# A change to a kernel

A Trainium2 kernel in raw Bass. Each change is traced through the code before it is run; then its result is given, and at the end why.

## The inputs

From the reference program:

~~~python
kernel_name = 'mk_xattn_ffn_d2_seqx_r8_54e696'
~~~

The reference program's inputs, by name, type and shape:

~~~text
x: float32 [32, 128, 128]
ctx_1024: float32 [32, 128, 128]
L0_xattn_w_q: float32 [128, 128]
L0_xattn_b_q: float32 [128]
L0_xattn_w_k: float32 [128, 128]
L0_xattn_b_k: float32 [128]
L0_xattn_w_v: float32 [128, 128]
L0_xattn_b_v: float32 [128]
L0_xattn_w_o: float32 [128, 128]
L0_xattn_b_o: float32 [128]
L0_ffn_gate_w: float32 [8, 128]
L0_ffn_expert_w: float32 [8, 128, 128]
L1_xattn_Wq: float32 [128, 128]
L1_xattn_bq: float32 [128]
L1_xattn_Wk: float32 [128, 128]
L1_xattn_bk: float32 [128]
L1_xattn_Wv: float32 [128, 128]
L1_xattn_bv: float32 [128]
L1_xattn_Wo: float32 [128, 128]
L1_xattn_bo: float32 [128]
L1_ffn_router_w: float32 [128, 8]
L1_ffn_gate_proj: float32 [8, 128, 352]
L1_ffn_up_proj: float32 [8, 128, 352]
L1_ffn_down_proj: float32 [8, 352, 128]
~~~

## The kernel

This version passes the check below. Parts that the changes do not touch are left out, as marked.

~~~python
from contextlib import ExitStack
import concourse.bass as bass
from concourse import mybir
ALU = mybir.AluOpType
ACT = mybir.ActivationFunctionType
AX_X = mybir.AxisListType.X
F32 = mybir.dt.float32
BF16 = mybir.dt.bfloat16
FP16 = mybir.dt.float16
I32 = mybir.dt.int32
B = 32
T = 128
# ... lines 13 to 23 left out
HALF = 64
# ... lines 25 to 36 left out
SPARE = 2 * B * T
NEG = -1e30
EPS = 1e-5
def earlier(count):
    return max(count, 0) if isinstance(count, int) else count
class Group:
    def __init__(self, turn, p):
        self.turn, self.p, self.n = turn, p, turn * 2 + p
    def after(self):
        return Group(self.turn, 1) if self.p == 0 else Group(self.turn + 1, 0)
    def before(self):
        return Group(self.turn, 0) if self.p == 1 else Group(self.turn - 1, 1)
class Seq:
    def __init__(self, g, b):
        self.g, self.b, self.m, self.p, self.turn = g, b, g.n * G + b, b % 2, g.n * (G // 2) + b // 2
    def ahead(self, k):
        if 0 <= self.b + k < G:
            return Seq(self.g, self.b + k)
        return Seq(self.g.after(), self.b + k - G) if k > 0 else Seq(self.g.before(), self.b + k + G)
def all_groups(eng, body, count=NG):
    for n in range(count):
        body(Group(n // 2, n % 2))
def middle_groups(eng, body, count=NG):
    for n in range(1, count - 1):
        body(Group(n // 2, n % 2))
def seq(n):
    return 0 <= n < B
class Batch:
    def __init__(self, i, start, count):
        self.i, self.p, self.start, self.count, self.last = i, i % ROWS, start, count, start + count - 1
        self.halves = count // G
        self.halves_before = start // G
        self.sent_before = 0
    def applies(self, b):
        return self.last + 5 + b // G
    def turns(self, h):
        return self.last + 6 + h
    def scores(self):
        return self.last + 5 + self.halves
    def counts(self):
        return self.scores() + 2
    def moves(self, b):
        return self.counts() + 1 + b
def batches(counts):
    out, start, sent = [], 0, [0] * ROWS
    for i, c in enumerate(counts):
        out.append(Batch(i, start, c))
        out[i].sent_before = sent[i % ROWS]
        sent[i % ROWS] += SENT * c
        start += c
    return out
SENT = 16 * 2
BMAX = 4
ROWS = 3
BATCHES = batches((BMAX,) * (B // BMAX))
WEIGHTS_IN = 16 * (3 + len(FCH))
FIRST, LAST = Group(0, 0), Group(NG // 2 - 1, 1)
NQ = SLOTS // G
LAST_TILES = Group(NQ // 2 - 1, 1)
def build(nc, a, out):
    ctx = ExitStack()
    in_use = []
    def sem(name):
        in_use.append(nc.alloc_semaphore(name=name))
        return in_use[-1]
    def clear_semaphores():
        nc.clear_and_free_semaphores(in_use)
        nc.all_engine_barrier()
        in_use.clear()
    def scratch(name, shape, dt):
        return nc.dram_tensor(name, shape, dt, kind="Internal").ap()
    with ctx:
        def sb(name, shape, dt=F32, to=ctx):
            return to.enter_context(nc.sbuf_tensor(name, shape, dt))
        banks = ctx.enter_context(nc.psum_tensor("bank", [128, 8 * 512], F32))
        bank = [banks[:, i * 512:(i + 1) * 512] for i in range(8)]
        q_parts = scratch("q_parts", (NG, 3, DH, H, GT), BF16)
        k_parts = scratch("k_parts", (2, NG, 3, DH, H, GT), BF16)
        sorted_in = scratch("sorted_in", (E * LIST + E * T, ROW), F32)
        results = scratch("results", (SPARE + 2 * T, D), F32)
        ident = sb("ident", [128, 128])
        ident4 = sb("ident4", [128, 4, 128], BF16)
        future = sb("future", [128, 128], BF16)
        earlier_tokens = sb("earlier_tokens", [128, 128], BF16)
        all_tokens = sb("all_tokens", [128, 128], BF16)
        tile_no_i, tile_no = sb("tile_no_i", [128, SLOTS], I32), sb("tile_no", [128, SLOTS])
        wq = [sb(f"wq{l}", [128, D]) for l in range(2)]
        wk = [sb(f"wk{l}", [128, D]) for l in range(2)]
        wv = [sb(f"wv{l}", [128, D]) for l in range(2)]
        wo = [sb(f"wo{l}", [128, D]) for l in range(2)]
        bq = [sb(f"bq{l}", [128, 1]) for l in range(2)]
        bk = [sb(f"bk{l}", [128, 1]) for l in range(2)]
        bv = [sb(f"bv{l}", [128, D]) for l in range(2)]
        bo = [sb(f"bo{l}", [128, D]) for l in range(2)]
        expert0_w = sb("expert0_w", [128, E, D])
        gate0_w = sb("gate0_w", [128, E])
        x_res = sb("x_res", [128, B, D])
        minus_half, epsilon = sb("minus_half", [128, G]), sb("epsilon", [128, G])
        pool_cell, dve_cell = sb("pool_cell", [128, NC]), sb("dve_cell", [128, 1])
        rank = sb("expert_rank", [128, G, E])
        odd_slot = sb("odd_slot", [128, G])
        padding = sb("padding", [128, 1, ROW])
        gate_w, up_w, down_w = sb("gate_w", [128, E, F]), sb("up_w", [128, E, F]), sb("down_w", [128, E, len(FCH), D])
        router_w = sb("router_w", [128, E])
        tile_expert, tile_row = sb("tile_expert", [128, SLOTS], I32), sb("tile_row", [128, SLOTS], I32)
        weights_in = nc.alloc_semaphore(name="weights_in")
        pick = sb("pick", [128, H2, T], BF16)
        attn = ExitStack()
        qq = [sb(f"qq{p}", [128, H2, GT], BF16, attn) for p in range(QK_BUFS)]
        kk = [sb(f"kk{p}", [128, H2, GT], BF16, attn) for p in range(QK_BUFS)]
        values = [sb(f"values{l}", [128, B, H, VW], to=attn) for l in range(2)]
        early_in = [nc.alloc_semaphore(name=f"early_in{l}") for l in range(2)]
        def load_side(eng, l, g, side, signal):
            tile, src, runs = (qq, q_parts[g], RUNS) if side == "q" else (kk, k_parts[l][g], K_RUNS)
            for slot, part, count in runs:
                by_half = src[part:part + count].rearrange("c d (a i) t -> a (c d) i t", a=2)
                for s in range(2):
                    row = s * HALF + slot * DH
                    eng.dma_start(tile[g % QK_BUFS][row:row + count * DH], by_half[s]).then_inc(signal, 16)
        def store_parts(eng, to, tile, signal):
            eng.dma_start(to.rearrange("c d h t -> (d h) c t"), tile[:]).then_inc(signal, 16)
        def prepare():
            loaded, zeroed = sem("p_loaded"), sem("p_zeroed")
            turned, kept, made, counted = sem("p_turned"), sem("p_kept"), sem("p_made"), sem("p_counted")
            picked = sem("p_picked")
            with ExitStack() as own, nc.Block() as block:
                w_raw = [sb(f"w_raw{i}", [128, D], to=own) for i in range(4)]
                qk_raw = [sb(f"qk_raw{i}", [128, D], to=own) for i in range(2)]
                e_raw = sb("e_raw", [128, E, D], to=own)
                g_raw = sb("g_raw", [E, D], to=own)
                loads = [(w_raw[i][:], a[n]) for i, n in enumerate(
                    ("L0_xattn_w_q", "L0_xattn_w_k", "L0_xattn_w_v", "L0_xattn_w_o"))]
                loads += [(g_raw[:], a["L0_ffn_gate_w"]),
                          (e_raw[:], a["L0_ffn_expert_w"].rearrange("e f h -> f e h")),
                          (qk_raw[0][:], a["L1_xattn_Wq"]), (qk_raw[1][:], a["L1_xattn_Wk"]),
                          (wv[1][:], a["L1_xattn_Wv"]), (wo[1][:], a["L1_xattn_Wo"])]
                for l, pre in enumerate(("L0_xattn_b_", "L1_xattn_b")):
                    loads += [(bq[l][:], a[pre + "q"].rearrange("(h d) -> d h", d=DH)),
                              (bk[l][:], a[pre + "k"].rearrange("(h d) -> d h", d=DH)),
                              (bv[l][:], a[pre + "v"].partition_broadcast(128)),
                              (bo[l][:], a[pre + "o"].partition_broadcast(128))]
                @block.sync
                def _(sp):
                    for to, src in loads:
                        sp.dma_start(to, src, allow_slow_non_contiguous=True).then_inc(loaded, 16)
                    sp.wait_ge(loaded, 16 * len(loads))
                @block.gpsimd
                def _(pool):
                    pool.memset(ident[:], 0.0).then_inc(zeroed, 1)
                    pool.memset(ident4[:], 0.0).then_inc(zeroed, 1)
                    pool.memset(future[:], 0.0).then_inc(zeroed, 1)
                    pool.memset(pick[:], 0.0).then_inc(zeroed, 1)
                    pool.memset(earlier_tokens[:], 1.0).then_inc(zeroed, 1)
                    pool.memset(all_tokens[:], 1.0)
                    pool.iota(tile_no_i[:], pattern=[[1, SLOTS]], base=0, channel_multiplier=0).then_inc(counted, 1)
                    pool.memset(minus_half[:], -0.5).then_inc(made, 1)
                    pool.memset(epsilon[:], EPS)
                    for t in range(G):
                        pool.memset(odd_slot[:, t:t + 1], float(t % 2 * T))
                    pool.memset(pool_cell[:], 0.0)
                    for e in range(E):
                        pool.memset(rank[:, :, e], float(E - e))
                    pool.memset(padding[:], 0.0).then_inc(zeroed, 1)
                    pool.wait_ge(zeroed, 6)
                    pool.iota(padding[:, :, ROW - 1:ROW].bitcast(I32), pattern=[[1, 1], [1, 1]], base=SPARE,
                              channel_multiplier=1)
                    pool.affine_select(out=ident[:], in_=ident[:], compare_op=ALU.not_equal, fill=1.0, base=0,
                                       pattern=[[-1, 128]], channel_multiplier=1).then_inc(made, 1)
                    pool.affine_select(out=ident4[:], in_=ident4[:], compare_op=ALU.not_equal, fill=1.0, base=0,
                                       pattern=[[0, 4], [-1, 128]], channel_multiplier=1).then_inc(made, 1)
                    pool.affine_select(out=future[:], in_=future[:], compare_op=ALU.is_ge, fill=NEG, base=0,
                                       pattern=[[1, 128]], channel_multiplier=-1).then_inc(made, 1)
                    pool.affine_select(out=earlier_tokens[:], in_=earlier_tokens[:], compare_op=ALU.is_gt, fill=0.0,
                                       base=0, pattern=[[1, 128]], channel_multiplier=-1)
                    for i in range(4):
                        if i:
                            pool.wait_ge(picked, i)
                        pool.affine_select(out=pick[:], in_=pick[:], compare_op=ALU.not_equal, fill=1.0,
                                           base=-(i // 2 * HALF + i % 2 * H2), pattern=[[-1, H2], [0, T]],
                                           channel_multiplier=1).then_inc(picked, 1)
                    for l in range(2):
                        pool.memset(values[l][:, :, :, DH:VW], 1.0)
                @block.tensor
                def _(pe):
                    pe.wait_ge(loaded, 16 * len(loads))
                    pe.wait_ge(made, 4)
                    for i in range(4):
                        pe.transpose(bank[0][:, i * D:(i + 1) * D], w_raw[i][:], ident[:])
                    for e in range(E):
                        pe.transpose(bank[1 + e // 4][:, e % 4 * D:(e % 4 + 1) * D], e_raw[:, e, :], ident[:])
                    pe.transpose(bank[3][:, 0:E], g_raw[:], ident[0:E, 0:E]).then_inc(turned, 1)
                @block.vector
                def _(dve):
                    dve.wait_ge(counted, 1)
                    dve.tensor_copy(tile_no[:], tile_no_i[:])
                    dve.wait_ge(loaded, 16 * len(loads))
                    for i, w in enumerate((wq, wk)):
                        dve.tensor_copy(w[1][:].rearrange("p (d h) -> p d h", d=DH),
                                        qk_raw[i][:].rearrange("p (h d) -> p d h", d=DH))
                    dve.wait_ge(turned, 1)
                    for i, w in enumerate((wq, wk)):
                        dve.tensor_copy(w[0][:].rearrange("p (d h) -> p d h", d=DH),
                                        bank[0][:, i * D:(i + 1) * D].rearrange("p (h d) -> p d h", d=DH))
                    for i, w in enumerate((wv, wo)):
                        dve.tensor_copy(w[0][:], bank[0][:, (i + 2) * D:(i + 3) * D])
                    for c in range(2):
                        dve.tensor_copy(expert0_w[:, 4 * c:4 * c + 4, :], bank[1 + c][:].rearrange("p (e d) -> p e d", e=4))
                    dve.tensor_copy(gate0_w[:], bank[3][:, 0:E]).then_inc(kept, 1)
        def row_stats(dve, g, src, ln):
            for t in range(G):
                last = dve.bn_stats(ln.stats[g.p][:, t, :], src[:, t, :])
            last.then_inc(ln.stats_s, 1)
            dve.wait_ge(ln.stats_s, g.n + 1)
            dve.memset(dve_cell[:], 0.0)
            for t in range(G):
                last = dve.bn_aggr(ln.mv[g.p][:, t, :], ln.stats[g.p][:, t, :])
            last.then_inc(ln.mv_s, 1)
        def row_rstd(pool, g, ln):
            pool.wait_ge(ln.mv_s, g.n + 1)
            pool.tensor_tensor(ln.veps[g.p][:], ln.mv[g.p][:, :, 1], epsilon[:], ALU.add).then_inc(ln.veps_s, 1)
            pool.wait_ge(ln.veps_s, g.n + 1)
            pool.tensor_tensor(ln.rstd[g.p][:], ln.veps[g.p][:], minus_half[:], ALU.pow).then_inc(ln.rstd_s, 1)
        def row_apply(dve, g, src, ln):
            dve.wait_ge(ln.rstd_s, g.n + 1)
            for t in range(G):
                last = dve.tensor_scalar(ln.xn[g.p][:, t, :], src[:, t, :], ln.mv[g.p][:, t, 0:1],
                                         ln.rstd[g.p][:, t:t + 1], ALU.subtract, ALU.mult)
            last.then_inc(ln.xn_s, 1)
        class Norm:
            def __init__(self, name, own):
                two = lambda k, shape: [sb(f"{name}_{k}{p}", shape, to=own) for p in range(2)]
                self.stats, self.mv = two("stats", [128, G, 6]), two("mv", [128, G, 2])
                self.veps, self.rstd, self.xn = two("veps", [128, G]), two("rstd", [128, G]), two("xn", [128, G, D])
                self.stats_s, self.mv_s, self.veps_s, self.rstd_s, self.xn_s = (
                    sem(f"{name}_{k}") for k in ("stats", "mv", "veps", "rstd", "xn"))
        def rows(x, g):
            return x[bass.ds(g.n * G, G)].rearrange("b t d -> t b d")
        def project():
            KEYS = 2
            x_in, c_in = [sem(f"pj_x_in{p}") for p in range(2)], [sem(f"pj_c_in{p}") for p in range(2)]
            c_turned, x_turned, c_kept, x_kept = sem("pj_c_turned"), sem("pj_x_turned"), sem("pj_c_kept"), sem("pj_x_kept")
            kq_ps, v_ps = sem("pj_kq_ps"), sem("pj_v_ps")
            part0, rest0, part1, part2, v_sum = (sem(f"pj_{k}") for k in ("part0", "rest0", "part1", "part2", "v_sum"))
            kq_out = [[sem(f"pj_kq_out{p}{i}") for i in range(3)] for p in range(2)]
            with ExitStack() as own, nc.Block() as block:
# ... lines 282 to 285 left out
                rest = [sb(f"pj_rest{i}", [128, GT], to=own) for i in range(3)]
# ... lines 287 to 293 left out
                def _(sp):
                    def load(g):
                        sp.wait_ge(c_turned, earlier(g.n - 1))
                        sp.dma_start(c_g[g.p][:], rows(a["ctx_1024"], g)).then_inc(c_in[g.p], 16)
                        sp.wait_ge(ln.stats_s, earlier(g.n - 1))
                        sp.dma_start(x_of(g), rows(a["x"], g)).then_inc(x_in[g.p], 16)
                    def store(g):
                        for i, (_, _, to) in enumerate(items):
                            sp.wait_ge(part2, g.n * 3 + i + 1)
                            store_parts(sp, to[g.n], parts[g.p][i], kq_out[g.p][i])
                    def early(g):
                        for i, side in ((0, "k"), (2, "q")):
                            sp.wait_ge(kq_out[g % 2][i], STORED * (g // 2 + 1))
                            load_side(sp, 0, g, side, early_in[0])
# ... lines 308 to 316 left out
                    for s in kq_out[0] + kq_out[1]:
                        sp.wait_ge(s, STORED * (NG // 2))
                @block.tensor
                def _(pe):
                    def turn(g):
                        pe.wait_ge(c_in[g.p], g.turn * 16 + 16)
# ... lines 323 to 346 left out
                    def body(g):
                        turn(g.after())
                        products(g)
                    turn(FIRST)
# ... lines 351 to 354 left out
                def _(act):
# ... lines 356 to 362 left out
                    def first_parts(g):
                        for i, (_, b, _) in enumerate(items):
                            act.wait_ge(kq_ps, g.n * 3 + i + 1)
                            act.wait_ge(kq_out[g.p][i], earlier(g.turn * STORED))
# ... lines 367 to 381 left out
                def _(dve):
                    def stats(g):
                        dve.wait_ge(x_in[g.p], g.turn * 16 + 16)
# ... lines 385 to 415 left out
                def _(pool):
                    def cut(g, i):
                        pool.wait_ge(part1, g.n * 3 + i + 1)
                        pool.wait_ge(kq_out[g.p][i], earlier(g.turn * STORED))
                        pool.tensor_tensor(part(g, i, 2), rest[i][:], part(g, i, 1), ALU.subtract
                                           ).then_inc(part2, 1)
                    def bias(g):
                        pool.wait_ge(ln.xn_s, g.n + 1)
                        pool.tensor_tensor(x_of(g), x_of(g), bo[0][:].unsqueeze(1).broadcast_to([128, G, D]), ALU.add)
                    row_rstd(pool, FIRST, ln)
                    row_rstd(pool, FIRST.after(), ln)
                    for n in range(NG):
                        g = Group(n // 2, n % 2)
                        if n + 2 < NG:
                            row_rstd(pool, g.after().after(), ln)
                        for i in range(3):
                            cut(g, i)
                        bias(g)
        def attention(l):
            causal = l == 1
            scale = DH ** -0.5
            s = lambda name: sem(f"a{l}_{name}")
            qk_in = [s(f"qk_in{p}") for p in range(QK_BUFS)]
            s_ps, max_s, hi_s, split_s, mt_ps, mt_s = s("s_ps"), s("max"), s("hi"), s("split"), s("mt_ps"), s("mt")
            st_ps, exp_s, masked_s, pv_s = s("st_ps"), s("exp"), s("masked"), s("pv")
            ot_s, ot_ps, rec_s, norm_s, on_ps, on_s = s("ot"), s("ot_ps"), s("rec"), s("norm"), s("on_ps"), s("on")
            y_ps, y_s, zero_s = s("y_ps"), s("y"), s("zero")
            cleared = s("cleared")
            PAIRS = NC // 2
            ST = 2 if causal else 3
            END = B + 3
            with ExitStack() as own, nc.Block() as block:
                neg_max = [sb(f"nm{l}{p}", [128, H], to=own) for p in range(2)]
                max_parts = [sb(f"mp{l}{p}", [128, 2, HALF], BF16, own) for p in range(2)]
                max_t = [sb(f"mt{l}{p}", [128, T], BF16, own) for p in range(3)]
                probs_pair = [sb(f"pr{l}{u}", [128, 2 * C4 * T], to=own) for u in range(PAIRS)]
                probs = [probs_pair[c // 2][:, c % 2 * C4 * T:(c % 2 + 1) * C4 * T] for c in range(NC)]
                o_t = [sb(f"ot{l}{p}", [128, C4 * T], to=own) for p in range(2)]
                rec = [sb(f"rc{l}{p}", [128, H], to=own) for p in range(2)]
                o_n = [sb(f"on{l}{p}", [128, D], to=own) for p in range(2)]
                o_nt = [sb(f"ont{l}{p}", [128, T], to=own) for p in range(2)]
                s_pair, st_bank, o_bank, ot_bank, m_bank = banks[:, 0:1024], bank[2:2 + ST], bank[5], bank[6], bank[7]
                max_bank = m_bank[:, 0:T // 2].bitcast(BF16)
                if causal:
                    END = BATCHES[-1].moves(BATCHES[-1].count)
                    r_bank = bank[4]
                    stats_s, mv_s, veps_s, power_s, rstd_s, xn_s = s("stats"), s("mv"), s("veps"), s("power"), s("rstd"), s("xn")
                    turned, kept, sc_ps, small, laid_s = s("turned"), s("kept"), s("sc_ps"), s("small"), s("laid")
                    both_s, count_ps, diff_s, share_s, weighed_s = s("both"), s("count_ps"), s("diff"), s("share"), s("weighed")
                    placed_s, tagged, no_s = s("placed"), s("tagged"), s("no")
                    moved = [s(f"moved{p}") for p in range(ROWS)]
                    new = lambda name, shape, dt=F32: sb(f"rr{name}", shape, dt, own)
                    row = [new(f"row{p}", [128, 2, BMAX, ROW]) for p in range(ROWS)]
                    xn_t = new("xt", [128, BMAX * T])
                    stats_t, mv = new("stats", [128, B, 6]), new("mv", [128, B, 2])
                    veps, rstd, shift = new("veps", [128, B]), new("rstd", [128, B]), new("shift", [128, B])
                    ranked, left, pos = (new(k, [128, BMAX, E]) for k in ("rk", "lf", "ps"))
                    hot, hot_pos = new("hot", [128, 2, BMAX, E]), new("hp", [128, 2, BMAX, E])
                    both = {c: new(f"both{c}", [128, c + 1, E], BF16) for c in sorted({b.count for b in BATCHES})}
                    high, best, diff, den = [new(f"high{k}", [128, BMAX]) for k in range(2)], *(
                        new(k, [128, BMAX]) for k in ("best", "diff", "den"))
                    place, place_i = new("place", [128, 2, BMAX]), [new(f"pli{p}", [128, 2, BMAX], I32) for p in range(ROWS)]
                    free, base = new("free", [128, E]), new("base", [128, E])
                    count, tiles, first, value = (new(k, [128, E]) for k in ("count", "tiles", "first", "value"))
                    jump = new("jump", [128, E])
                    ends = [new(f"ends{i}", [128, E]) for i in range(2)]
                    more, passed, expert = new("more", [128, E, B]), new("passed", [128, SLOTS, E]), new("ex", [128, SLOTS])
                def columns(n):
                    return (n // G) % QK_BUFS, slice(n % G * T, (n % G + 1) * T)
                def half(a, rows):
                    return slice(a * HALF, a * HALF + rows)
                def halves_of_maxima(n):
                    return (*(max_parts[n % 2][:, :, k * H2:(k + 1) * H2].rearrange("q a (u j) -> q a u j", u=2) for k in range(2)),
                            neg_max[n % 2][:].rearrange("q (u a j) -> q a u j", u=2, a=2))
                @block.sync
                def _(sp):
                    def load(g):
                        sp.wait_ge(st_ps, (g - QK_BUFS + 1) * G * PAIRS)
                        for side in "kq":
                            load_side(sp, l, g, side, qk_in[g % QK_BUFS])
                    for g in range(QK_BUFS, NG):
                        load(g)
                    for g in range(NG - QK_BUFS, NG):
# ... lines 499 to 504 stand in the diff
                            if n // G < QK_BUFS:
                                pe.wait_ge(early_in[l], QK_BUFS * QK_IN)
                            else:
# ... lines 508 to 517 stand in the diff
                                               qq[buf][half(a, PROD), u * C4 + j, t], kk[buf][half(a, PROD), u * C4 + j, t],
                                               start=not causal, stop=True, skip_group_check=causal)
                        mm.then_inc(s_ps, 1)
                    def turn_maxima(n):
                        pe.wait_ge(split_s, n + 1)
                        pe.wait_ge(mt_s, n)
                        pe.wait_ge(y_s, earlier(n - 3))
                        pe.transpose(max_bank, max_parts[n % 2][:].rearrange("q a r -> q (a r)"), ident4[:, 0, :]).then_inc(mt_ps, 1)
                    def scores_t(n, u):
                        buf, t = columns(n)
                        if u == 0:
                            pe.wait_ge(mt_s, n + 1)
                        k = n * NC + u * 2
                        pe.wait_ge(exp_s, earlier(k + 2 - ST))
                        to = [st_bank[(k + a) % ST] for a in range(2)]
                        for j in range(C4):
                            for a in range(2):
                                pe.matmul(to[a][:, j * T:(j + 1) * T], kk[buf][half(a, PROD), u * C4 + j, t],
                                          qq[buf][half(a, PROD), u * C4 + j, t], start=True, stop=False, skip_group_check=True)
                            for a in range(2):
                                mm = pe.matmul(to[a][:, j * T:(j + 1) * T], pick[half(a, HALF), u * C4 + j, :],
                                               max_t[n % 3][half(a, HALF), :], start=False, stop=True, skip_group_check=True)
                        mm.then_inc(st_ps, 1)
                    def mix(n, c):
                        if c == 0:
                            pe.wait_ge(ot_s, n)
                        if causal:
                            pe.wait_ge(masked_s, n * PAIRS + c // 2 + 1)
                        else:
                            pe.wait_ge(exp_s, n * NC + c + 1)
                        for j in range(C4):
                            mm = pe.matmul(o_bank[32 * j:32 * j + VW, c * T:(c + 1) * T],
                                           values[l][:, n, c % 2 * H2 + c // 2 * C4 + j, :], probs[c][:, j * T:(j + 1) * T],
                                           start=True, stop=True)
                        mm.then_inc(pv_s, 1)
                    def turn_output(n):
                        pe.wait_ge(ot_s, n + 1)
                        pe.wait_ge(norm_s, n)
                        for c in range(NC):
                            to = c % 2 * PAIRS + c // 2
                            mm = pe.transpose(ot_bank[:, to * T:(to + 1) * T], o_t[n % 2][:, c * T:(c + 1) * T], ident[:])
                        mm.then_inc(ot_ps, 1)
                    def turn_normalised(n):
                        pe.wait_ge(norm_s, n + 1)
                        pe.wait_ge(mt_s, min(n + 4, B))
                        pe.wait_ge(y_s, n)
                        pe.transpose(m_bank[:, 0:T], o_n[n % 2][:], ident[:]).then_inc(on_ps, 1)
                    def project_out(n):
                        pe.wait_ge(on_s, n + 1)
                        pe.matmul(m_bank[:, 0:D], o_nt[n % 2][:], wo[l][:], start=True, stop=True).then_inc(y_ps, 1)
                    def turn_rows(bt, h):
                        pe.wait_ge(xn_s, bt.start + min(bt.count, G * h + G))
                        pe.wait_ge(placed_s, bt.i)
                        pe.wait_ge(kept, bt.halves_before + h)
                        for t in range(G):
                            mm = pe.transpose(r_bank[:, t * T:(t + 1) * T], row[bt.p][:, 0, G * h + t, 0:D], ident[:])
                        mm.then_inc(turned, 1)
                    def score_rows(bt):
                        pe.wait_ge(kept, bt.halves_before + bt.halves)
                        for b in range(bt.count):
                            mm = pe.matmul(r_bank[:, b * E:(b + 1) * E], xn_t[:, b * T:(b + 1) * T], router_w[:],
                                           start=True, stop=True)
                        mm.then_inc(sc_ps, 1)
                    def count_tokens(bt):
                        pe.wait_ge(both_s, bt.i + 1)
                        of = both[bt.count]
                        pe.matmul(r_bank[:, 0:(bt.count + 1) * E], earlier_tokens[:], of[:].rearrange("t b e -> t (b e)"),
                                  start=True, stop=False, skip_group_check=True)
                        for b in range(bt.count):
                            mm = pe.matmul(r_bank[:, (b + 1) * E:(bt.count + 1) * E].rearrange("t (b e) -> t b e", e=E),
                                           all_tokens[:], of[:, b:b + 1, :].broadcast_to([128, bt.count - b, E]),
                                           start=False, stop=True, skip_group_check=True)
                        mm.then_inc(count_ps, 1)
                    pe.wait_ge(zero_s, 1)
                    if causal:
                        pe.wait_ge(weights_in, WEIGHTS_IN)
                    for n in range(-AHEAD, END):
                        if seq(n + AHEAD):
                            scores(n + AHEAD, 0)
                        if seq(n):
# ... lines 598 to 626 left out
                def _(act):
# ... lines 628 to 647 left out
                    def lay_rows(bt, h):
                        some = slice(G * h, G * h + G)
# ... lines 650 to 655 left out
                    def high(n):
                        high_half, _, of = halves_of_maxima(n)
                        act.wait_ge(max_s, (n + 1) * PAIRS)
                        act.wait_ge(mt_ps, earlier(n - 1))
                        act.copy(high_half, of).then_inc(hi_s, 1)
# ... lines 661 to 704 left out
                def _(dve):
# ... lines 706 to 710 left out
                    def reduce_pair(n, u):
# ... lines 712 to 714 left out
                        dve.tensor_reduce(neg_max[n % 2][:, u * 2 * C4:(u + 1) * 2 * C4],
                                          s_pair.rearrange("q (h k) -> q h k", k=T), AX_X, ALU.max,
# ... lines 717 to 729 left out
                    def low(n):
                        high_half, low_half, of = halves_of_maxima(n)
                        dve.wait_ge(hi_s, n + 1)
                        dve.tensor_tensor(low_half, of, high_half, ALU.subtract).then_inc(split_s, 1)
# ... lines 734 to 740 left out
                    def deviation(bt):
                        some = slice(bt.start, bt.start + bt.count)
# ... lines 743 to 746 left out
                    def of_batch(bt):
                        some, shape = slice(0, bt.count), [128, bt.count, E]
# ... lines 749 to 859 left out
                def _(pool):
# ... lines 861 to 864 left out
                    def split(n):
                        high_half, low_half, of = halves_of_maxima(n)
                        pool.wait_ge(max_s, (n + 1) * PAIRS)
                        pool.wait_ge(mt_ps, earlier(n - 1))
                        pool.tensor_copy(high_half, of).then_inc(hi_s, 1)
                        pool.wait_ge(hi_s, n + 1)
                        pool.tensor_tensor(low_half, of, high_half, ALU.subtract).then_inc(split_s, 1)
                    def power(bt):
                        some = slice(bt.start, bt.start + bt.count)
# ... lines 874 to 916 left out
        def experts0():
            s = lambda name: sem(f"e0_{name}")
# ... lines 919 to 925 left out
            with ExitStack() as own, nc.Block() as block:
# ... lines 927 to 932 left out
                chosen, y_t = two("ch", [128, GT]), sb("e0y", [128, GT], to=own)
                parts, rest = two("parts", [128, 3, GT], BF16), sb("e0rest", [128, GT], to=own)
# ... lines 935 to 941 left out
                def _(sp):
                    def store_queries(g):
                        sp.wait_ge(part2, g.n + 1)
                        store_parts(sp, q_parts[g.n], parts[g.p], q_out[g.p])
                    def early(g):
                        sp.wait_ge(q_out[g % 2], STORED * (g // 2 + 1))
                        load_side(sp, 1, g, "q", early_in[1])
                    def load_weights():
                        sp.dma_start(router_w[:], a["L1_ffn_router_w"]).then_inc(weights_in, 16)
                        sp.dma_start(gate_w[:], a["L1_ffn_gate_proj"].rearrange("e d f -> d e f")).then_inc(weights_in, 16)
                        sp.dma_start(up_w[:], a["L1_ffn_up_proj"].rearrange("e d f -> d e f")).then_inc(weights_in, 16)
                        for f, (f0, fn) in enumerate(FCH):
                            sp.dma_start(down_w[0:fn, :, f, :], a["L1_ffn_down_proj"][:, f0:f0 + fn, :].rearrange("e f d -> f e d")
                                         ).then_inc(weights_in, 16)
                    def fill(first, n):
                        sp.dma_start(sorted_in[first:first + n * T].rearrange("(n p) d -> p n d", p=T),
                                     padding[:, 0:1, :].broadcast_to([128, n, ROW])).then_inc(filled, 16)
                    for g in range(QK_BUFS):
                        load_side(sp, 1, g, "k", early_in[1])
# ... lines 961 to 967 left out
                    for p in range(2):
                        sp.wait_ge(q_out[p], STORED * (NG // 2))
                    sp.wait_ge(filled, 16 * (E + 1))
# ... lines 971 to 1076 left out
                def _(pe):
                    def turn(g):
# ... lines 1079 to 1090 left out
                    def spread(g, e):
# ... lines 1092 to 1094 left out
                        for t in range(G):
                            mm = pe.matmul(hot_bank[e % 2][:, t * T:(t + 1) * T],
                                           hot[g.p][:, t, e:e + 1].broadcast_to([128, 128]), ident4[:, 0, :],
# ... lines 1098 to 1121 left out
                    def body(g, first=False, last=False):
# ... lines 1123 to 1127 left out
                        for e in range(E):
# ... lines 1129 to 1131 left out
                            if e == 3 and not last:
                                turn(g.after())
# ... lines 1134 to 1142 left out
                    turn(FIRST)
# ... lines 1144 to 1151 left out
                def _(act):
# ... lines 1153 to 1161 left out
                    def query_parts(g):
                        act.wait_ge(q_ps, g.n + 1)
                        act.wait_ge(q_out[g.p], earlier(g.turn * STORED))
# ... lines 1165 to 1191 left out
        def run_experts():
            s = lambda name: sem(f"ex_{name}")
# ... lines 1194 to 1197 left out
            with ExitStack() as mine, nc.Block() as block:
                two = lambda name, shape, dt=F32: [sb(f"ex{name}{p}", shape, dt, mine) for p in range(2)]
                x_g, x_t, y_g = two("x", [128, G, ROW]), two("xt", [128, GT]), two("y", [128, D])
                share, result, aside = two("sh", [128, G]), two("re", [128, G], I32), sb("exas", [128, G], to=mine)
# ... lines 1202 to 1209 left out
                def _(sp):
                    def load(g):
                        sp.wait_ge(turned, earlier(g.n - 1))
                        sp.wait_ge(tags_s, earlier(g.n - 1))
                        for t in range(G):
                            at = sp.value_load(tile_row[0:1, bass.ds(g.n * G + t, 1)], min_val=0, max_val=E * LIST + E * T - T)
                            sp.dma_start(x_g[g.p][:, t, :], sorted_in[bass.ds(at, T)]).then_inc(x_in[g.p], 16)
                    all_groups(sp, load, NQ)
# ... lines 1218 to 1234 left out
                def _(pe):
                    def turn(g):
                        pe.wait_ge(x_in[g.p], (g.turn + 1) * 16 * G)
# ... lines 1238 to 1265 left out
                    def body(g, first=False, last=False):
                        experts = {}
                        for t in range(G):
# ... lines 1269 to 1275 left out
                            if t == 1 and not last:
                                turn(g.after())
                    turn(FIRST)
# ... lines 1279 to 1285 left out
                def _(act):
# ... lines 1287 to 1300 left out
                    def keep_out(q):
# ... lines 1302 to 1304 left out
                        act.wait_ge(y_out[q.p], earlier(q.turn * 16))
# ... lines 1306 to 1325 left out
                def _(dve):
# ... lines 1327 to 1331 left out
                    def keep_tags(g):
                        dve.wait_ge(x_in[g.p], (g.turn + 1) * 16 * G)
# ... lines 1334 to 1350 left out
        def combine(x_dst):
            s = lambda name: sem(f"co_{name}")
            x_in, x_out = ([s(f"{k}{p}") for p in range(2)] for k in ("x_in", "x_out"))
            first_s, sum_s = s("first"), s("sum")
            with ExitStack() as mine, nc.Block() as block:
# ... lines 1356 to 1359 left out
                def _(sp):
                    def load(g):
                        sp.wait_ge(sum_s, earlier(g.n - 1))
                        sp.dma_start(y_g[g.p][:], rows(by_token, g)).then_inc(x_in[g.p], 16)
                    all_groups(sp, load)
# ... lines 1365 to 1373 left out
                def _(dve):
                    def add(g):
                        dve.wait_ge(x_in[g.p], (g.turn + 1) * 16)
                        dve.wait_ge(x_out[g.p], earlier(g.turn * 16))
# ... lines 1378 to 1410 left out
~~~

## The check

Each version is built for the chip and then run in the instruction-level simulator with its race detector on. The run must end, and the outputs must be finite and agree with the reference within bounds. A version can fail by a data race, a semaphore race, a deadlock, NaN or inf, wrong values, a read of memory that it has not written, or a refusal by the build. The simulator fills memory that was never written with NaN and refuses most reads of bytes that still belong to an earlier tile.

## Change 1, to the kernel above

~~~diff
--- before.py
+++ after.py
@@ -499,6 +499,12 @@
                         sp.wait_ge(qk_in[g % QK_BUFS], g // QK_BUFS * QK_IN)
                 @block.tensor
                 def _(pe):
+                    def hide(pair, of):
+                        for turn in range(2):
+                            for a in range(2):
+                                to = pair[(a + turn) % 2].rearrange("p (j c) -> p j c", c=T)
+                                pe.matmul(to[:, :, half(a, HALF)], of[half(a, HALF), :], ident4[half(a, HALF), :, half(a, HALF)],
+                                          start=turn == 0, stop=False, skip_group_check=True)
                     def scores(n, u):
                         buf, t = columns(n)
                         if u == 0 and n % G == 0:
@@ -508,10 +514,7 @@
                                 pe.wait_ge(qk_in[buf], n // G // QK_BUFS * QK_IN)
                         pe.wait_ge(max_s, earlier(n * PAIRS + u))
                         if causal:
-                            for a in range(2):
-                                pe.matmul(s_pair[:, a * 512:(a + 1) * 512], future[:],
-                                          ident4[:].rearrange("p a b -> p (a b)"), start=True, stop=False,
-                                          skip_group_check=True)
+                            hide([s_pair[:, a * 512:(a + 1) * 512] for a in range(2)], future)
                         for j in range(C4):
                             for a in range(2):
                                 mm = pe.matmul(s_pair[:, (a * C4 + j) * T:(a * C4 + j + 1) * T],
~~~

### Trace

1. Hunk one adds `hide(pair, of)` on the tensor queue: four matmuls over two banks, with operands `of[half(a, HALF), :]` and `ident4[half(a, HALF), :, half(a, HALF)]`. Hunk two, in `scores` under `if causal`, removes two 128-row matmuls (`future[:]` against all of `ident4`) and calls `hide` on the halves of `s_pair`, which are banks 0 and 1. No semaphore, wait or buffer is added or removed.

2. Are the mask values the same? The old output at [q, j*128+c] was the sum over k of future[k, q]*ident[k, c], that is future[c, q]. `future` keeps 0 where i - p >= 0 and takes NEG otherwise, so key c > query q is hidden. In `hide`, k and c both run over half a, and ident4 there is a 64x64 identity. The result is future[c, q] for c in 0..63 (a=0) or 64..127 (a=1). The values agree.

3. Is every column covered?
   - turn 0: a=0 writes bank 0, columns 0..63 of each j; a=1 writes bank 1, columns 64..127.
   - turn 1: a=0 writes `pair[1]`, bank 1, columns 0..63; a=1 writes `pair[0]`, bank 0, columns 64..127.
   
   Each bank gets 2*4*64 = 512 columns, each once.

4. Do the written-bits come out right? Turn 0 has `start=True` once per bank, clearing that bank's bits and setting its own columns. Turn 1 has `start=False` on different columns, finds the bits clear and overwrites. The product matmuls that follow have `start=not causal` = False and add. No second start clears the first. Bits and sums hold if the writes land one after another.

5. Shapes and operands: the stationary operand is [64, 128] BF16, moving [64, 4, 64] BF16, output [128, 4, 64] F32, 256 columns in one bank. Start partitions are 0 or 64 for both SBUF operands. `future` and `ident4` are written in `prepare`, over all 128 partitions. The operands are legal and written.

6. Can the vector engine still be reading the banks? `pe.wait_ge(max_s, earlier(n * PAIRS + u))` stands before the call. For n=0,u=0 it is 0; for n=1,u=0 it is 2; for n=31,u=1 it is 63. `reduce_pair` reads all of `s_pair`, and the wait still precedes the first new write. The cross-engine order is unchanged.

7. Does the new row split alter the order within the tensor engine? Rows 0..63 form one row tile (call it R0), rows 64..127 the other (R1). The issue order is now:
   - R0 -> bank 0
   - R1 -> bank 1
   - R0 -> bank 1
   - R1 -> bank 0
   - then the product matmuls for j=0: R0 -> bank 0, R1 -> bank 1.
   
   The Trainium skill's PSUM page says different row tiles cannot access the same bank at the same time, that software must synchronise them, and that two such writes raise PSUM_COLLISION at 4 or more fp32 columns.

8. Do the second and third matmuls overlap? The TensorE page measures matmuls in different row groups starting about 4 ns apart and running concurrently. R0's second can start once R0's first has streamed its 256 columns; R1's first, begun later, is then still finishing. Both write bank 1 in all four quadrants, since M=128. In-order start and end does not remove the overlap, and no semaphore stands between them. The fourth against the fifth is the same case on bank 0: R1 writes columns 64..127 and R0 at once accumulates onto columns 0..127, overlapping bytes.

9. Did the previous code hold such a pair here? The removed mask used all 128 rows, occupying both row tiles. In the product loop a selects both row tile and bank: R0 only bank 0, R1 only bank 1. In `scores_t` within a call `to[a]` goes with `half(a, ...)`. Across calls with ST=3 a bank swaps tiles, k%3 from R0 to R1, but `pe.wait_ge(exp_s, earlier(k + 2 - ST))` requires the earlier chunk to have been consumed. With ST=2 the banks keep their tiles. So, the 128-row mask apart, the printed code keeps one row tile per bank until a semaphore has passed; `hide` breaks this in every causal call, 32*2 times.

10. Weighing: values, coverage, bits, shapes and the reader's wait all close. What stays open is two row tiles writing one bank back to back with nothing but queue order, met first in layer 1's first `scores(0, 0)`. It occurs on every schedule, and the forecast is a PSUM bank conflict reported as a data race. The uncertainty is whether the detector holds row tiles to this rule; if it does not, the arithmetic would pass.

Verdict before the run: it fails with a data race (chance of passing: 35 in 100).

### Result

The version failed with a data race.

~~~text
PsumBankConflict: PSUM bank conflict (core 0): PE WRITE(bank) and the earlier PE WRITE(bank) both use PSUM bank 1, partitions 0-31, and nothing orders them: the earlier instruction is PE instruction #2895 and engine PE is only synchronized with PE instructions through #2893. PSUM collision: two Tensor Engine matmuls from different row tiles (stationary operands at SBUF partitions 64 and 0, tiling mode 64x128) write the same PSUM bank quadrant (partitions 0-127 and 0-127) without ordering. The PE array runs different row tiles of one tiling mode concurrently; on trn2 this is NRT error 1004 (PSUM_COLLISION) at 4 or more fp32 columns per matmul and silently wrong sums at 1-2 columns.
Prior Instruction I-7044 :  PE Matmult out=[dt.float32@bank_set+576:[[4096, 128], [128, 4], [1, 64]]] in=[dt.bfloat16@ident4_set+32832:[[512, 64], [128, 4], [1, 64]], dt.bfloat16@future_set+8192:[[128, 64], [1, 128]]] start_tensor_calc=True stop_tensor_calc=False tile_size=(64, 128) tile_position=(64, 0) 
Current Instruction I-7045 :  PE Matmult out=[dt.float32@bank_set+512:[[4096, 128], [128, 4], [1, 64]]] in=[dt.bfloat16@ident4_set:[[512, 64], [128, 4], [1, 64]], dt.bfloat16@future_set:[[128, 64], [1, 128]]] start_tensor_calc=False stop_tensor_calc=False tile_size=(64, 128) tile_position=(0, 0) 
~~~

## Trying a fix

Steps 7 and 8 found it: I-7044, from partition 64, and I-7045, from partition 0, both write bank 1 through `hide`. Only a completion wait between the turns separates them; step 8's bank 0 pair, against the first products, needs a second wait after turn 1.

~~~diff
--- before.py
+++ after.py
@@ -464,4 +464,5 @@
                     both_s, count_ps, diff_s, share_s, weighed_s = s("both"), s("count_ps"), s("diff"), s("share"), s("weighed")
                     placed_s, tagged, no_s = s("placed"), s("tagged"), s("no")
+                    hidden_s = s("hidden")
                     moved = [s(f"moved{p}") for p in range(ROWS)]
                     new = lambda name, shape, dt=F32: sb(f"rr{name}", shape, dt, own)
@@ -500,10 +501,12 @@
                 @block.tensor
                 def _(pe):
-                    def hide(pair, of):
+                    def hide(pair, of, k):
                         for turn in range(2):
                             for a in range(2):
                                 to = pair[(a + turn) % 2].rearrange("p (j c) -> p j c", c=T)
-                                pe.matmul(to[:, :, half(a, HALF)], of[half(a, HALF), :], ident4[half(a, HALF), :, half(a, HALF)],
-                                          start=turn == 0, stop=False, skip_group_check=True)
+                                mm = pe.matmul(to[:, :, half(a, HALF)], of[half(a, HALF), :], ident4[half(a, HALF), :, half(a, HALF)],
+                                               start=turn == 0, stop=False, skip_group_check=True)
+                            mm.then_inc(hidden_s, 1)
+                            pe.wait_ge(hidden_s, k * 2 + turn + 1)
                     def scores(n, u):
                         buf, t = columns(n)
@@ -515,5 +518,5 @@
                         pe.wait_ge(max_s, earlier(n * PAIRS + u))
                         if causal:
-                            hide([s_pair[:, a * 512:(a + 1) * 512] for a in range(2)], future)
+                            hide([s_pair[:, a * 512:(a + 1) * 512] for a in range(2)], future, n * PAIRS + u)
                         for j in range(C4):
                             for a in range(2):
~~~

Each turn ends with an increment on its last matmul, and matmuls complete in order, so the wait covers both row tiles before a bank changes tile. The products then start after turn 1 has landed. The count reaches 2 * 64 = 128 and needs calls in the order that `max_s` already assumes. The remaining risks are that order in left-out lines, one more semaphore, and a detector that ignores the queue's wait on itself; all look small. Chance of passing: 88 in 100.

The patched version passed the check.

The run confirms that both waits satisfy the check and that the count and call order hold; the patched version was not run on a chip. The patch cures the fault. It gives up overlap across the two turns and into the products, and keeps it within a turn. "Only a completion wait" is too strong: a layout with one row tile per bank would also serve. The total of 128 takes `PAIRS` as 2, and the line that defines `NC` is left out.

## Why change 1 failed

The rule that decides the case stands in the message and on the Trainium skill's PSUM page: matmuls from different row tiles of one tiling mode may not write one bank and quadrant at the same time, and software must synchronise them. Disjoint columns do not help.

Before the change the mask matmuls used all 128 rows, and in the products `a` picked both row tile and bank.

A chip would be harmed: the page measures error 1004 for such writes at 4 or more fp32 columns.

The trace in hindsight. The forecast was right, by the right cause; steps 7 and 8 decided it, and both hold. The result settles the doubt in step 10 whether the detector holds row tiles to the rule. Step 8's further pair, fourth against fifth on bank 0, was not reached in the failing run, and in the patched version a wait already stands between the two, so no run shows that pair unordered. Steps 6 and 9 take `PAIRS` as 2, though the line that defines `NC` is left out; the 512-column `o_t` indexed by `c * T` fits `NC` = 4.

To carry over. When a matmul is split into pieces on different row tiles, list for each piece in issue order its row tile, its tiling mode, its PSUM bank and the quadrants it writes. Look for a bank and quadrant that changes row tile within one tiling mode with nothing between that waits for the earlier piece to complete, even at disjoint columns.
